# A change to a kernel

A Trainium2 kernel in Tile for eight cores. Each change is traced through the code before it is run; then its result is given, and at the end why.

## The inputs

From the reference program:

~~~python
kernel_name = 'mk_metaformer_d1_conv_nhwc512_r4_25d84a'
~~~

The reference program's inputs, by name, type and shape, before any split over the cores:

~~~text
x: bfloat16 [16, 16, 48, 128]
L0_conv_Wq: bfloat16 [128, 128]
L0_conv_Wk: bfloat16 [128, 128]
L0_conv_Wv: bfloat16 [128, 128]
L0_conv_Wo: bfloat16 [128, 128]
L0_conv_rel_pos_bias: bfloat16 [95, 8]
L0_conv_particle_rel_pos_bias: bfloat16 [31, 8]
L0_ffn_Wg: bfloat16 [128, 8]
L0_ffn_W1: bfloat16 [8, 128, 512]
L0_ffn_b1: bfloat16 [8, 512]
L0_ffn_W2: bfloat16 [8, 512, 128]
L0_ffn_b2: bfloat16 [8, 128]
~~~

## The kernel

This version passes the check below. Parts that the changes do not touch are left out, as marked.

~~~python
import math
import concourse.bass as bass
import concourse.tile as tile
from concourse import mybir
from concourse.masks import make_identity
BF = mybir.dt.bfloat16
F32 = mybir.dt.float32
ALU = mybir.AluOpType
ACTF = mybir.ActivationFunctionType
NB = 2
T, N, C = 48, 16, 128
L = T * N
TL, TG = 6, 8
NI = 12
MASK = -1.0e30
def input_shard_spec():
    return {"x": (("core_a", "core_b", "hbm"), None, None, None)}
def kernel(tc: tile.TileContext, ins: dict, outs: list) -> None:
    nc = tc.nc
    x, out = ins["x"], outs[0]
    Wq, Wk, Wv, Wo = (ins["L0_conv_" + n] for n in ("Wq", "Wk", "Wv", "Wo"))
    rel, prel = ins["L0_conv_rel_pos_bias"], ins["L0_conv_particle_rel_pos_bias"]
    Wg, W1, b1, W2, b2 = (ins["L0_ffn_" + n] for n in ("Wg", "W1", "b1", "W2", "b2"))
    from contextlib import ExitStack
    with ExitStack() as ctx:
        const = ctx.enter_context(tc.sbuf_pool(name="const", bufs=1))
        work = ctx.enter_context(tc.sbuf_pool(name="work", bufs=2))
        ppool = ctx.enter_context(tc.sbuf_pool(name="ppool", bufs=5))
        hpool = ctx.enter_context(tc.sbuf_pool(name="hpool", bufs=5))
        ps_big = ctx.enter_context(tc.psum_pool(name="ps_big", bufs=2))
        ps_acc = ctx.enter_context(tc.psum_pool(name="ps_acc", bufs=1))
        ps_m = ctx.enter_context(tc.psum_pool(name="ps_m", bufs=1))
        m_count = [0]
        m_tags = [["m0", "m1"]]
        def m_tile(shape, dtype, name):
            m_count[0] += 1
            return ps_m.tile(shape, dtype, name=name, tag=m_tags[0][m_count[0] % len(m_tags[0])])
        halves = [True]
        def mm(out, lhsT, rhs, start=True, stop=True):
            for c0 in ((0, 64) if halves[0] else (0,)):
                c = slice(c0, c0 + 64) if halves[0] else slice(0, 128)
                nc.tensor.matmul(out[c], lhsT=lhsT[:, c], rhs=rhs, start=start, stop=stop, skip_group_check=True)
        def tp(out, in_):
            for c0 in ((0, 64) if halves[0] else (0,)):
                c = slice(c0, c0 + 64) if halves[0] else slice(0, 128)
                nc.tensor.transpose(out[c], in_[:, c], ident[:])
        ET = mybir.EngineType
        ctx.enter_context(tc.manual_schedule(engines={ET.PE, ET.Activation, ET.DVE, ET.Pool}))
        X = const.tile([128, NB, L], BF, name="X")
        def load_x(eng, b):
            eng.dma_start(out=X[:, b, :], in_=x[b].rearrange("n (tg tl) c -> (n tg) (tl c)", tl=TL))
        wq = const.tile([128, 128], BF, name="wq")
        wk = const.tile([128, 128], BF, name="wk")
        wv = const.tile([128, 128], BF, name="wv")
        Tt = const.tile([128, T, 8], BF, name="Tt")
        Pt = const.tile([128, N, 8], BF, name="Pt")
        ra, pa = rel[:, :], prel[:, :]
        def load_tables(eng, h0):
            eng.dma_start(out=Tt[h0 + 16:h0 + 64].rearrange("p t h -> p (t h)"),
                          in_=bass.AP(ra.tensor, ra.offset, [[8, 48], [1, 384]]))
            eng.dma_start(out=Pt[h0:h0 + 16].rearrange("p t h -> p (t h)"),
                          in_=bass.AP(pa.tensor, pa.offset, [[8, 16], [1, 128]]))
        warm = const.tile([128, 512], BF, name="warm")
# ... lines 64 to 68 left out
        nc.sync.dma_start(out=wk[:], in_=Wk[:, :])
        nc.sync.dma_start(out=wq[:], in_=Wq[:, :])
        nc.sync.dma_start(out=wv[:], in_=Wv[:, :])
        load_tables(nc.sync, 0)
        load_x(nc.sync, 1)
        woa = const.tile([128, 2, 128], BF, name="woa")
        wg = const.tile([128, 8], BF, name="wg")
        b2r = const.tile([8, 128], BF, name="b2r")
        w1 = const.tile([128, 8, 512], BF, name="w1")
        w1raw = const.tile([128, 8, 512], BF, name="w1raw")
        w1last = const.tile([128, 8, 512], BF, name="w1last")
        w2 = const.tile([128, 32, 128], BF, name="w2")
        w1f = w1[:].rearrange("p e f -> p (e f)")
        def late_loads():
            for a in range(4):
                nc.sync.dma_start(out=woa[32 * a:32 * a + 16, :, :],
                                  in_=Wo[:, :].rearrange("(g a e) c -> a e g c", g=2, a=4)[a])
            nc.sync.dma_start(out=wg[:], in_=Wg[:, :])
            nc.sync.dma_start(out=b2r[:], in_=b2[:, :])
            wl = W1[:, 127, :]
            nc.sync.dma_start(out=w1last[:], in_=bass.AP(wl.tensor, wl.offset, [[0, 128], [128 * 512, 8], [1, 512]]))
            for e in range(0, 8, 4):
                nc.sync.dma_start(out=w1raw[:, e:e + 4, :], in_=W1[e:e + 4].rearrange("e d f -> d e f"))
            for e in range(0, 8, 4):
                nc.sync.dma_start(out=w2[:, 4 * e:4 * e + 16, :],
                                  in_=W2[e:e + 4].rearrange("e (i p) d -> p (e i) d", p=128))
        eps1 = const.tile([128, 1], F32, name="eps1")
        mhalf = const.tile([128, 6], F32, name="mhalf")
        ebase = const.tile([128, 6], F32, name="ebase")
        Et = const.tile([128, T], BF, name="Et")
        En = const.tile([128, N], BF, name="En")
        maskc = const.tile([128, 4], F32, name="maskc")
        sel4 = const.tile([128, 4], BF, name="sel4")
        onec = const.tile([128, 1], BF, name="onec")
# ... lines 103 to 107 left out
        ident = const.tile([128, 128], BF, name="ident")
        def half_consts(h0):
            hs = slice(h0, h0 + 64)
            nc.gpsimd.affine_select(out=Et[hs], in_=Et[hs], pattern=[[1, T]],
                                    compare_op=ALU.is_equal, fill=0.0, base=-63, channel_multiplier=1)
            nc.gpsimd.affine_select(out=En[hs], in_=En[hs], pattern=[[1, N]],
                                    compare_op=ALU.is_equal, fill=0.0, base=-15, channel_multiplier=1)
        def head_mask(h0):
            m = maskc[h0:h0 + 64]
            nc.gpsimd.affine_select(out=m, in_=m, pattern=[[-16, 4]],
                                    compare_op=ALU.is_ge, fill=0.0, base=0, channel_multiplier=1)
            nc.gpsimd.affine_select(out=m, in_=m, pattern=[[16, 4]],
                                    compare_op=ALU.is_ge, fill=0.0, base=15, channel_multiplier=-1)
        def causal(h0):
            hs = slice(h0, h0 + 64)
            nc.gpsimd.affine_select(out=Tt[hs], in_=Tt[hs], pattern=[[-1, T], [0, 8]],
                                    compare_op=ALU.is_ge, fill=MASK, base=63, channel_multiplier=-1)
        QA = [[const.tile([128, L], BF, name=f"qa{b}{g}") for g in range(2)] for b in range(NB)]
        KB = [[const.tile([128, 4, NI, 64], BF, name=f"kb{b}{g}") for g in range(2)] for b in range(NB)]
        VB = [const.tile([128, NI, 4, 64], BF, name=f"vb{b}") for b in range(NB)]
        qrows = [slice(0, 64), slice(64, 128)]
        brows = [slice(64, 128), slice(0, 64)]
        def onehot_rows(copy, g):
            r = brows[g]
            copy(out=QA[0][g][r].rearrange("p (t n) -> p t n", n=N),
                 in_=Et[r].unsqueeze(2).broadcast_to([64, T, N]))
            r = slice(r.start, r.start + 16)
            copy(out=QA[0][g][r].rearrange("p (t n) -> p t n", n=N),
                 in_=En[r].unsqueeze(1).broadcast_to([16, T, N]))
        def bias_rows(eng, g, i0, ni):
            r = brows[g]
            eng.tensor_tensor(
                out=KB[0][g][r, :, i0:i0 + ni, :].rearrange("p a i (tl n) -> p a (i tl) n", n=N),
                in0=Tt[r, 4 * i0:4 * (i0 + ni), 4 * g:4 * g + 4].rearrange("p t a -> p a t").unsqueeze(3).broadcast_to([64, 4, 4 * ni, N]),
                in1=Pt[r, :, 4 * g:4 * g + 4].rearrange("p n a -> p a n").unsqueeze(2).broadcast_to([64, 4, 4 * ni, N]),
                op=ALU.add)
        def vb_static(b, eng):
            eng.memset(VB[b][:], 0.0)
            for a2 in range(2):
                eng.memset(VB[b][64 * a2:64 * a2 + 64, :, :, 32 * a2 + 16:32 * a2 + 17], 1.0)
        def ln_stats(src, tg):
            st = work.tile([128, TL, 6], F32, name="st", tag="st" + tg)
            mv = work.tile([128, TL, 2], F32, name="mv", tag="mv" + tg)
            for tl in range(TL):
                nc.vector.bn_stats(out=st[:, tl, :], in_=src[:, tl, :])
            for tl in range(TL):
                nc.vector.bn_aggr(out=mv[:, tl, :], in_=st[:, tl, :])
            return mv
        def ln_rstd(mv, eps, tg):
            rs = work.tile([128, TL], F32, name="rs", tag="rs" + tg)
            ve = work.tile([128, TL], F32, name="ve", tag="ve" + tg)
            nc.vector.tensor_scalar(out=ve[:], in0=mv[:, :, 1], scalar1=eps, scalar2=None, op0=ALU.add)
            nc.gpsimd.tensor_tensor(out=rs[:], in0=ve[:], in1=mhalf[:], op=ALU.pow)
            return rs
        def ln_apply(src, dst, mv, rs):
            for tl in range(TL):
                nc.vector.tensor_scalar(out=dst[:, tl, :], in0=src[:, tl, :], scalar1=mv[:, tl, 0:1],
                                        scalar2=rs[:, tl:tl + 1], op0=ALU.subtract, op1=ALU.mult)
        def x_tok(b):
            return X[:, b, :].rearrange("p (tl c) -> p tl c", c=C)
        XT = [const.tile([128, L], BF, name=f"XT{b}") for b in range(NB)]
        kT = [const.tile([128, L], BF, name=f"kT{b}") for b in range(NB)]
        def make_xt(b, xn, after=None):
            pt = m_tile([128, TL, 128], BF, "pt")
            for tl in range(TL):
                tp(pt[:, tl, :], xn[:, tl, :])
            if after is not None:
                after()
            for h in range(2):
                nc.vector.tensor_copy(
                    XT[b][:].rearrange("c (tg tl n) -> c tl tg n", tl=TL, n=N)[:, :, 4 * h:4 * h + 4],
                    pt[:].rearrange("c tl (n tg) -> c tl tg n", n=N)[:, :, 4 * h:4 * h + 4])
        def proj(b, w, h, out=None):
            p = m_tile([128, 384], F32, "pj") if out is None else out
            mm(p, w, XT[b][:, 384 * h:384 * h + 384])
            return p
        def k_out(b, p, h, c0=0, c1=384):
            nc.vector.tensor_copy(kT[b][:, 384 * h + c0:384 * h + c1], p[:, c0:c1])
        def q_out(b, p, h, g, eng):
            r = qrows[g]
            o, i = QA[b][g][r, 384 * h:384 * h + 384], p[r]
            if eng is nc.scalar:
                nc.scalar.mul(out=o, in_=i, mul=0.25)
            else:
                nc.vector.tensor_scalar(out=o, in0=i, scalar1=0.25, scalar2=None, op0=ALU.mult)
        def k_blocks(b, g, i0, ni, engs=None):
            r = qrows[g]
            for ua in range(4):
                eng = engs[ua] if engs else nc.vector
                eng.tensor_scalar(out=KB[b][g][r, ua, i0:i0 + ni, :],
                                  in0=kT[b][r, 64 * i0:64 * (i0 + ni)].rearrange("p (i k) -> p i k", k=64),
                                  scalar1=maskc[r, ua:ua + 1], scalar2=None, op0=ALU.mult)
        def v_proj(b, i0):
            pv = m_tile([128, 6, 4, 16], F32, "pv")
            for i in range(6):
                for a2 in range(2):
                    nc.tensor.matmul(pv[64 * a2:64 * a2 + 64, i], lhsT=XT[b][:, 64 * (i0 + i):64 * (i0 + i) + 64],
                                     rhs=wv[:].rearrange("c (p a e) -> c a p e", a=2, e=16)[:, a2],
                                     start=(i == 0), stop=(i == 5), skip_group_check=True)
            for a2 in range(2):
                r = slice(64 * a2, 64 * a2 + 64)
                nc.vector.tensor_copy(VB[b][r, i0:i0 + 6, :, 32 * a2:32 * a2 + 16], pv[r])
        last_exp = [None]
        NOSYNC = mybir.DependencyInfo(mybir.DependencyClass.NoSync, mybir.DependencyReason.DATA)
# ... lines 212 to 222 left out
        first_k, last_k = {}, {}
        ptiles = []
        for t0 in range(0, total, 1024):
# ... lines 226 to 231 left out
        for tile_ in ptiles:
# ... lines 233 to 237 left out
        def s_step(b, g, tile_):
            t0, w, mine, _ = tile_
            S = ps_big.tile([128, 1024], F32, name="S", tag="big")
            P = ppool.tile([128, 1024], BF, name="P")
            for (p, n, i, u, q) in mine:
                for a2 in range(2):
                    rows = slice(64 * a2, 64 * a2 + 64)
                    nc.tensor.matmul(S[rows, p - t0:p - t0 + n], lhsT=KB[b][g][:, 2 * u + a2, i, :],
                                     rhs=QA[b][g][:, q:q + n], start=True, stop=True)
            last_exp[0] = nc.scalar.activation(out=P[:, :w], in_=S[:, :w], func=ACTF.Exp)
            return P
        def av_step(b, g, tile_, P, accs):
            t0, w, _, av = tile_
            for pc in av:
                p, n, i, u, q = pc
                hi = q >= 512
                q0 = q - 512 * hi
                nc.tensor.matmul(accs[hi][64 * u:64 * u + 64, q0:q0 + n], lhsT=VB[b][:, i, 2 * g + u, :],
                                 rhs=P[:, p - t0:p - t0 + n], start=first_k[(u, hi)] is pc,
                                 stop=last_k[(u, hi)] is pc, skip_group_check=True)
        YS = [[const.tile([128, L], BF, name=f"ys{b}{g}") for g in range(2)] for b in range(NB)]
        def attention_stream(order, stages):
            slots = [(b, g, j) for (b, g) in order for j in range(len(ptiles))]
            accs = {}
            pend = []
            acc = ps_acc.tile([128, 1024], F32, name="acc", tag="acc")
            def flush():
                b, g, j, P = pend.pop(0)
                if j == 0:
                    accs[(b, g)] = [acc[:, 0:512], acc[:, 512 + 256 * g:768 + 256 * g]]
                a = accs[(b, g)]
                av_step(b, g, ptiles[j], P, a)
                if j == lo_end:
                    nc.vector.tensor_copy(YS[b][g][:, 0:512], a[0])
                if j == len(ptiles) - 1:
                    nc.vector.tensor_copy(YS[b][g][:, 512:768], a[1])
            for k, (b, g, j) in enumerate(slots):
                P = s_step(b, g, ptiles[j])
                pend.append((b, g, j, P))
                if len(pend) > 2:
                    flush()
                for f in stages.get(k, ()):
                    f()
            while pend:
                flush()
        flag = const.tile([1, 1], mybir.dt.int32, name="flag")
        okc = const.tile([128, NB], F32, name="okc")
        okb = const.tile([128, NB], BF, name="okb")
        SAFE = float(NB * 48 * 128)
        def check(b, lt):
            lf = lt[:].rearrange("p g j a -> p (g j a)")
            ge = work.tile([128, 48], F32, name="ge")
            nc.vector.tensor_scalar(out=ge[:], in0=lf, scalar1=1e-25, scalar2=None, op0=ALU.is_ge)
            ok = work.tile([128, 48], F32, name="ok")
            nc.vector.scalar_tensor_tensor(out=ok[:], in0=lf, scalar=1e30, in1=ge[:],
                                           op0=ALU.is_le, op1=ALU.mult, accum_out=okc[:, b:b + 1])
            nc.vector.tensor_copy(okb[:, b:b + 1], okc[:, b:b + 1])
        def count_bad():
            pc = m_tile([1, 1], F32, "pc")
            for b in range(NB):
                nc.tensor.matmul(pc[:], lhsT=okb[:, b:b + 1], rhs=onec[:], start=(b == 0), stop=(b == NB - 1))
            nc.vector.tensor_scalar(out=flag[:], in0=pc[:], scalar1=-1.0, scalar2=SAFE, op0=ALU.mult, op1=ALU.add)
        selh = const.tile([4, 4, 64], BF, name="selh")
        def make_selh():
            nc.gpsimd.memset(selh[:], 1.0)
            nc.gpsimd.affine_select(out=selh[:], in_=selh[:], pattern=[[-1, 4], [0, 64]], compare_op=ALU.is_equal,
                                    fill=0.0, base=0, channel_multiplier=1)
        def attention_with_max(b):
            for g in range(2):
                mx = const.tile([128, 6, 4], F32, name="mx", tag="mx")
                nc.vector.memset(mx[:], -3.0e38)
                with tc.For_i(0, NI, 1) as i:
                    for j in range(6):
                        sp = m_tile([128, 4, 64], F32, "sp")
                        nc.tensor.matmul(sp[:], lhsT=QA[b][g][:, 128 * j:128 * j + 128],
                                         rhs=KB[b][g][:, :, bass.ds(i, 1), :].rearrange("p a i k -> p a (i k)"),
                                         start=True, stop=True)
                        m1 = work.tile([128, 4], F32, name="m1")
                        nc.vector.tensor_reduce(out=m1[:], in_=sp[:], axis=mybir.AxisListType.X, op=ALU.max)
                        nc.vector.tensor_tensor(out=mx[:, j, :], in0=mx[:, j, :], in1=m1[:], op=ALU.max)
                nm = work.tile([128, 6, 4], BF, name="nm")
                nc.vector.tensor_scalar(out=nm[:], in0=mx[:], scalar1=-1.0, scalar2=None, op0=ALU.mult)
                pn = m_tile([4, L], BF, "pn")
                for j in range(6):
                    nc.tensor.transpose(pn[:, 128 * j:128 * j + 128], nm[:, j, :], ident[:])
                nmt = const.tile([4, L], BF, name="nmt", tag="nmt")
                nc.vector.tensor_copy(nmt[:], pn[:])
                ya = const.tile([128, L], F32, name="ya", tag="ya")
                nc.vector.memset(ya[:], 0.0)
                with tc.For_i(0, NI, 1) as i:
                    kbi = work.tile([128, 4, 64], BF, name="kbi")
                    nc.vector.tensor_copy(kbi[:], KB[b][g][:, :, bass.ds(i, 1), :].rearrange("p a i k -> p a (i k)"))
                    vbi = work.tile([128, 4, 64], BF, name="vbi")
                    nc.vector.tensor_copy(vbi[:], VB[b][:, bass.ds(i, 1), :, :].rearrange("p i u k -> p (i u) k"))
                    for q0, q1 in ((0, 512), (512, L)):
                        acc = ps_acc.tile([128, 512], F32, name="gacc", tag="acc")
                        for u in range(2):
                            S = m_tile([128, 512], F32, "fS")
                            P = work.tile([128, 512], BF, name="fP")
                            for a2 in range(2):
                                rows = slice(64 * a2, 64 * a2 + 64)
                                nc.tensor.matmul(S[rows, 0:q1 - q0],
                                                 lhsT=kbi[:, 2 * u + a2, :],
                                                 rhs=QA[b][g][:, q0:q1], start=True, stop=False)
                                nc.tensor.matmul(S[rows, 0:q1 - q0], lhsT=selh[:, 2 * u + a2, :],
                                                 rhs=nmt[:, q0:q1], start=False, stop=True)
                            nc.scalar.activation(out=P[:, 0:q1 - q0], in_=S[:, 0:q1 - q0], func=ACTF.Exp)
                            nc.tensor.matmul(acc[64 * u:64 * u + 64, 0:q1 - q0],
                                             lhsT=vbi[:, 2 * g + u, :],
                                             rhs=P[:, 0:q1 - q0], start=True, stop=True, skip_group_check=True)
                        nc.vector.tensor_tensor(out=ya[:, q0:q1], in0=ya[:, q0:q1], in1=acc[:, 0:q1 - q0], op=ALU.add)
                nc.vector.tensor_copy(YS[b][g][:], ya[:])
        X1B = const.tile([128, NB, TL, C], F32, name="X1B")
        b2b = const.tile([128, 128], F32, name="b2b")
        two = const.tile([8, 128], BF, name="two")
        def b2_sum():
            pb2 = m_tile([128, 128], F32, "pb2")
            mm(pb2, two, b2r[:])
            nc.vector.tensor_copy(b2b[:], pb2[:])
        def fold_w1(e):
            nc.gpsimd.tensor_tensor(out=w1[:, e, :], in0=w1raw[:, e, :], in1=w1last[:, e, :], op=ALU.subtract)
            if e == 7:
                nc.sync.dma_start(out=w1[127:128], in_=b1[:, :].unsqueeze(0))
        tiles = [(b, tl) for b in range(NB) for tl in range(TL)]
        sizes = [4, 4, 2, 1, 1]
        chunks = [tiles[sum(sizes[:k]):sum(sizes[:k + 1])] for k in range(len(sizes))]
        WT = [const.tile([128, 2, n, 128], BF, name=f"wt{c}") for c, n in enumerate(sizes)]
        def post(b):
            lt = m_tile([128, 2, 6, 4], F32, "lt")
            for g in range(2):
                for j in range(6):
                    mm(lt[:, g, j, :], YS[b][g][:, 128 * j:128 * j + 128], sel4[:])
            check(b, lt)
            R = work.tile([128, 2, 6, 4], BF, name="R")
            with nc.allow_low_precision("softmax normalizer in bf16"):
                nc.vector.reciprocal(out=R[:], in_=lt[:])
            RX = work.tile([128, 2, 6, 4, 32], BF, name="RX")
            for g in range(2):
                nc.gpsimd.tensor_copy(RX[:, g], R[:, g].unsqueeze(3).broadcast_to([128, 6, 4, 32]))
            yield 3
            YN = [work.tile([128, L], BF, name=f"yn{g}") for g in range(2)]
            for g in range(2):
                for j0 in (0, 3):
                    rb = m_tile([128, 384], F32, "rb")
                    for j in range(3):
                        mm(rb[:, 128 * j:128 * j + 128], RX[:, g, j0 + j].rearrange("p a e -> p (a e)"), ident[:])
                    cs = slice(128 * j0, 128 * j0 + 384)
                    hv = lambda ap: ap.rearrange("p (tg tl n) -> p tg tl n", tl=TL, n=N)
                    nc.vector.tensor_tensor(
                        out=YN[g][:].rearrange("p (tl n tg) -> p tg tl n", tl=TL, n=N)[:, 4 * (j0 // 3):4 * (j0 // 3) + 4],
                        in0=hv(YS[b][g][:, cs]), in1=hv(rb[:]), op=ALU.mult)
                yield 1
            X1 = work.tile([128, TL, C], F32, name="X1")
            for t0 in (0, 3):
                po = m_tile([128, 3, C], F32, "po")
                for j in range(3):
                    for g in range(2):
                        mm(po[:, j, :], YN[g][:, 128 * (t0 + j):128 * (t0 + j) + 128], woa[:, g, :],
                           start=g == 0, stop=g == 1)
                nc.vector.tensor_tensor(out=X1[:, t0:t0 + 3, :],
                                        in0=X[:, b, :].rearrange("p (tl c) -> p tl c", c=C)[:, t0:t0 + 3, :],
                                        in1=po[:], op=ALU.add)
            yield 1
            mv = ln_stats(X1, "b")
            rs = ln_rstd(mv, 1e-5, "b")
            nc.gpsimd.tensor_tensor(out=X1B[:, b], in0=X1[:],
                                    in1=b2b[:].unsqueeze(1).broadcast_to([128, TL, C]), op=ALU.add)
            yield 3
            xn2 = work.tile([128, TL, C], BF, name="xn2")
# ... lines 407 to 411 left out
            XT2 = work.tile([128, TL, 128], BF, name="XT2")
# ... lines 413 to 417 left out
            m8 = work.tile([128, TL, 8], F32, name="m8")
            for tl in range(TL):
                nc.vector.max(out=m8[:, tl, :], in_=pg[:, tl, :])
            d = work.tile([128, TL], F32, name="d")
            nc.vector.tensor_tensor(out=d[:], in0=m8[:, :, 1], in1=m8[:, :, 0], op=ALU.subtract)
            e = work.tile([128, TL], F32, name="e")
# ... lines 424 to 429 left out
            pp = work.tile([128, 2, TL], F32, name="pp")
# ... lines 431 to 433 left out
            wx = work.tile([128, 2, TL, C], BF, name="wx")
            nc.gpsimd.memset(wx[:, :, :, 127:128], 1.0)
            for c, ch in enumerate(chunks):
# ... lines 437 to 451 left out
                yield 1
        def stepper(gen):
            wait = [0]
            def step():
                if wait[0] > 0:
                    wait[0] -= 1
                if wait[0] == 0:
                    wait[0] = next(gen, 10 ** 9)
            return step
        def out_chunk(c, acc):
            ch, nt = chunks[c], sizes[c]
            runs = []
            for j, (b, tl) in enumerate(ch):
                if runs and runs[-1][1] == b:
                    runs[-1][3] += 1
                else:
                    runs.append([j, b, tl, 1])
            O = const.tile([128, nt, C], BF, name=f"O{c}")
            for j, b, tl, n in runs:
                nc.vector.tensor_tensor(out=O[:, j:j + n, :], in0=acc[:, j:j + n, :],
                                        in1=X1B[:, b, tl:tl + n, :], op=ALU.add)
            every = const.tile([128, 8, nt, C], BF, name=f"every{c}")
            ev = every[:].rearrange("p r j c -> p r (j c)")
            with tc.collective(replica_groups=[list(range(8))], shared_outs=[every[:]], sems=1) as cc:
                (recv,) = cc.sems
                cc.remote_dma_broadcast_einops(ev, O[:].rearrange("p j c -> p (j c)"), remote_sem=recv, repeat="R p f -> S p R f")
                cc.wait_inc(recv, 16, acquire=[every[:]])
            for j, b, tl, n in runs:
                ov = out[:, :, :, :].rearrange("(r b) n (tg tl) c -> b (n tg) r tl c", b=2, tl=TL)[b]
                nc.sync.dma_start(out=ov[:, :, tl:tl + n, :].rearrange("p r tl c -> p r (tl c)"),
                                  in_=every[:, :, j:j + n, :].rearrange("p r j c -> p r (j c)"))
        K_CHECK = 5
        def ffn_stream(pre_check, at_check, fallback, stages):
            units = []
            for c, nt in enumerate(sizes):
                nh = 4 // nt
                units += [(c, h0, nh) for h0 in range(0, 32, nh)]
            accs = {}
            pend = []
            def front(k, c, h0, nh, H):
                nt = sizes[c]
                pool, tag = (ps_acc, "acc") if k % 3 == 2 else (ps_big, "big")
                G = pool.tile([128, nh, 2, nt * 128], F32, name="G", tag=tag)
                wv_ = WT[c][:].rearrange("p k j t -> p (k j t)")
                for h in range(nh):
                    gv = G[:, h].rearrange("p k t -> p (k t)")
                    for q in range(0, 256 * nt, 512):
                        q1 = min(q + 512, 256 * nt)
                        nc.tensor.matmul(gv[:, q:q1], lhsT=w1f[:, 128 * (h0 + h):128 * (h0 + h) + 128],
                                         rhs=wv_[:, q:q1], start=True, stop=True, skip_group_check=True)
                return nc.scalar.activation(out=H[:], in_=G[:], func=ACTF.Gelu)
            def back(k, c, h0, nh, H):
                nt = sizes[c]
                acc = accs[c]
                HS = hpool.tile([128, nh, nt * 128], BF, name="HS", tag="HS")
                nc.vector.tensor_tensor(out=HS[:], in0=H[:, :, 0, :], in1=H[:, :, 1, :], op=ALU.add)
                for h in range(nh):
                    for j in range(nt):
                        ht = h0 + h
                        nc.tensor.matmul(acc[:, j, :], lhsT=HS[:, h, 128 * j:128 * j + 128], rhs=w2[:, ht, :],
                                         start=(ht == 0 and j == 0), stop=(ht == 31 and j == nt - 1), skip_group_check=True)
            def new_h(c, nh):
                return hpool.tile([128, nh, 2, sizes[c] * 128], BF, name="H", tag="H")
            def flush():
                k, c, h0, nh, H = pend.pop(0)
                if h0 == 0:
                    accs[c] = ps_m.tile([128, sizes[c], 128], F32, name="facc", tag="m1" if c in (0, 1, 3) else "m0")
                back(k, c, h0, nh, H)
                if h0 + nh == 32:
                    out_chunk(c, accs[c])
            for k, (c, h0, nh) in enumerate(units):
                H = new_h(c, nh)
                gi = front(k, c, h0, nh, H)
                if k == 0:
                    tc.add_manual_dep(gi.ins, last_exp[0].ins.name, NOSYNC, reason="one table switch")
                pend.append((k, c, h0, nh, H))
                if len(pend) > 3:
                    flush()
                if k < len(pre_check):
                    pre_check[k]()
                if k == K_CHECK:
                    def redo():
                        n_back = k + 1 - len(pend)
                        for c2, h2, nh2 in units[:n_back]:
                            H2 = new_h(c2, nh2)
                            front(0, c2, h2, nh2, H2)
                            back(0, c2, h2, nh2, H2)
                        for p_ in pend:
                            front(0, *p_[1:])
                    fallback(redo)
                elif k > K_CHECK:
                    stages()
            while pend:
                flush()
        junk = work.tile([128, 2], F32, name="junk")
        nc.scalar.activation(out=junk[:, 0:1], in_=eps1[:], func=ACTF.Sqrt)
        nc.gpsimd.memset(ident[:], 1.0)
        nc.gpsimd.affine_select(out=ident[:], in_=ident[:], pattern=[[-1, 128]], compare_op=ALU.is_equal,
# ... lines 550 to 554 left out
        bias_rows(nc.gpsimd, 0, 2, 2)
        head_mask(64)
        causal(0)
        fill_ps = ps_acc.tile([128, 512], F32, name="fill", tag="acc")
        def warm_up(k, n=512):
            for _ in range(k):
                nc.tensor.matmul(fill_ps[:, 0:n], lhsT=warm[:, 0:128], rhs=warm[:, 0:n], start=True, stop=True)
        warm_up(12)
        vb_static(0, nc.vector)
        onehot_rows(nc.scalar.copy, 0)
        onehot_rows(nc.scalar.copy, 1)
        mv0 = ln_stats(x_tok(0), "a")
        sd0 = work.tile([128, TL], F32, name="sd0")
        nc.scalar.activation(out=sd0[:], in_=mv0[:, :, 1], func=ACTF.Sqrt, bias=eps1[:, 0:1])
        nc.scalar.activation(out=junk[:, 1:2], in_=eps1[:], func=ACTF.Exp)
        bias_rows(nc.vector, 0, 0, 2)
        rs0 = work.tile([128, TL], F32, name="rs0")
        nc.vector.reciprocal(out=rs0[:], in_=sd0[:])
        nm0 = work.tile([128, TL], F32, name="nm0")
        nc.vector.scalar_tensor_tensor(out=nm0[:], in0=mv0[:, :, 0], scalar=-1.0, in1=rs0[:], op0=ALU.mult, op1=ALU.mult)
        xn0 = work.tile([128, TL, C], BF, name="xn", tag="xn")
        for tl in range(TL):
            if tl % 2:
                nc.scalar.activation(out=xn0[:, tl, :], in_=x_tok(0)[:, tl, :], func=ACTF.Identity,
                                     scale=rs0[:, tl:tl + 1], bias=nm0[:, tl:tl + 1])
            else:
                nc.vector.tensor_scalar(out=xn0[:, tl, :], in0=x_tok(0)[:, tl, :], scalar1=mv0[:, tl, 0:1],
                                        scalar2=rs0[:, tl:tl + 1], op0=ALU.subtract, op1=ALU.mult)
        make_xt(0, xn0, after=lambda: warm_up(2, 256))
        pq = ps_big.tile([128, 2, 512], F32, name="pq", tag="big")
        pq0, pq1 = pq[:, 0, 0:384], pq[:, 1, 0:384]
        pk0 = proj(0, wk, 0)
        proj(0, wq, 0, out=pq0)
        proj(0, wq, 1, out=pq1)
        pk1 = proj(0, wk, 1)
        warm_up(4)
        k_out(0, pk0, 0, 0, 128)
        q_out(0, pq0, 0, 0, nc.scalar)
        q_out(0, pq1, 1, 0, nc.scalar)
        k_blocks(0, 0, 0, 2)
        k_out(0, pk0, 0, 128, 384)
        bias_rows(nc.gpsimd, 0, 4, 3)
        bias_rows(nc.gpsimd, 0, 7, 3)
# ... lines 598 to 611 left out
        def b1_xn():
            xn = work.tile([128, TL, C], BF, name="xn", tag="xn")
            ln_apply(x_tok(1), xn, st["mv"], st["rs"])
            st["xn"] = xn
        def b1_stats():
            mv = ln_stats(x_tok(1), "a")
            st.update(mv=mv, rs=ln_rstd(mv, 1e-6, "a"))
        def b1_q(h):
            p = proj(1, wq, h)
            for g in range(2):
                q_out(1, p, h, g, nc.vector)
        step0 = stepper(post(0))
        slots = {
            0: [lambda: k_blocks(0, 0, 2, 4), lambda: q_out(0, pq0, 0, 1, nc.vector), lambda: q_out(0, pq1, 1, 1, nc.vector)],
            1: [lambda: v_proj(0, 0)],
            2: [lambda: k_out(0, pk1, 1), lambda: k_blocks(0, 0, 6, 6)],
            3: [lambda: v_proj(0, 6)],
            4: [lambda: bias_rows(nc.vector, 1, 0, 3), lambda: bias_rows(nc.vector, 1, 3, 3)],
            5: [lambda: k_blocks(0, 1, 0, 12)],
            6: [static_b1, b1_stats],
# ... lines 632 to 638 left out
            19: [lambda: v_proj(1, 6)],
            21: [lambda: k_blocks(1, 1, 0, 12), b2_sum],
        }
        for e in range(8):
            slots.setdefault(8 + e, []).append(lambda e=e: fold_w1(e))
        for k in range(23, 40):
            slots.setdefault(k, []).append(step0)
        attention_stream([(0, 0), (0, 1), (1, 0), (1, 1)], slots)
        for _ in range(12):
            step0()
        halves[0] = False
        m_tags[0] = ["m0"]
        def fallback(redo):
            bad = nc.values_load(flag[0:1, 0:1], min_val=0, max_val=int(SAFE))
            with tc.If(bad > 0, preferred_fallthrough_block=False):
                for b in range(NB):
                    attention_with_max(b)
                for _ in post(0):
                    pass
                redo()
        def check1():
            lt = m_tile([128, 2, 6, 4], F32, "lt")
            for g in range(2):
                for j in range(6):
                    nc.tensor.matmul(lt[:, g, j, :], lhsT=YS[1][g][:, 128 * j:128 * j + 128], rhs=sel4[:],
                                     start=(g == 0 and j == 0), stop=(g == 1 and j == 5), skip_group_check=True)
            check(1, lt)
        ffn_stream([lambda: None, check1, lambda: None, count_bad], None, fallback, stepper(post(1)))
~~~

## The check

Each version is built for the chip and then run in the instruction-level simulator with its race detector on. The run must end, and the outputs must be finite and agree with the reference within bounds. A version can fail by a data race, a semaphore race, a deadlock, NaN or inf, wrong values, a read of memory that it has not written, or a refusal by the build. The simulator fills memory that was never written with NaN and refuses most reads of bytes that still belong to an earlier tile. Tile gives a tile its slot at its first write; tiles of one tag take their slots in the order in which the code first writes them, while other ready work may be reordered; a deadlock over slots is found when the kernel is built. The race detector takes semaphore waits and drains, with what follows from them, as order. Queue order serves between TensorE's matmuls and transposes, except in the row-tile case below; on another engine it does not order a compute instruction's write after an earlier compute instruction's read, whatever the distance. It also counts as data races, when nothing orders them, two engines on one PSUM bank and 32-partition quadrant, reads included; two matmuls from different row tiles of one tiling mode into one bank and quadrant; and two Pool instructions in which different Q7 cores both read or both write the same 16 partitions, the cores being counted from each operand's start partition. A wait on an engine's compute instruction covers its earlier compute instructions. Most reads of SBUF or PSUM bytes last written under another tensor's name are refused, padding included.

## Change 1, to the kernel above

~~~diff
--- before.py
+++ after.py
@@ -26,9 +26,8 @@
         const = ctx.enter_context(tc.sbuf_pool(name="const", bufs=1))
         work = ctx.enter_context(tc.sbuf_pool(name="work", bufs=2))
         ppool = ctx.enter_context(tc.sbuf_pool(name="ppool", bufs=5))
-        hpool = ctx.enter_context(tc.sbuf_pool(name="hpool", bufs=5))
+        hpool = ctx.enter_context(tc.sbuf_pool(name="hpool", bufs=4))
         ps_big = ctx.enter_context(tc.psum_pool(name="ps_big", bufs=2))
-        ps_acc = ctx.enter_context(tc.psum_pool(name="ps_acc", bufs=1))
         ps_m = ctx.enter_context(tc.psum_pool(name="ps_m", bufs=1))
         m_count = [0]
         m_tags = [["m0", "m1"]]
@@ -48,7 +47,7 @@
         ctx.enter_context(tc.manual_schedule(engines={ET.PE, ET.Activation, ET.DVE, ET.Pool}))
         X = const.tile([128, NB, L], BF, name="X")
         def load_x(eng, b):
-            eng.dma_start(out=X[:, b, :], in_=x[b].rearrange("n (tg tl) c -> (n tg) (tl c)", tl=TL))
+            eng.dma_start(out=X[:, b, :], in_=x[b].rearrange("n (tg tl) c -> tg n (tl c)", tl=TL))
         wq = const.tile([128, 128], BF, name="wq")
         wk = const.tile([128, 128], BF, name="wk")
         wv = const.tile([128, 128], BF, name="wv")
@@ -71,6 +70,7 @@
         nc.sync.dma_start(out=wv[:], in_=Wv[:, :])
         load_tables(nc.sync, 0)
         load_x(nc.sync, 1)
+        XR = const.tile([128, NB, L], BF, name="XR")
         woa = const.tile([128, 2, 128], BF, name="woa")
         wg = const.tile([128, 8], BF, name="wg")
         b2r = const.tile([8, 128], BF, name="b2r")
@@ -85,6 +85,8 @@
                                   in_=Wo[:, :].rearrange("(g a e) c -> a e g c", g=2, a=4)[a])
             nc.sync.dma_start(out=wg[:], in_=Wg[:, :])
             nc.sync.dma_start(out=b2r[:], in_=b2[:, :])
+            for b in range(NB):
+                nc.sync.dma_start(out=XR[:, b, :], in_=x[b].rearrange("n (tg tl) c -> (n tg) (tl c)", tl=TL))
             wl = W1[:, 127, :]
             nc.sync.dma_start(out=w1last[:], in_=bass.AP(wl.tensor, wl.offset, [[0, 128], [128 * 512, 8], [1, 512]]))
             for e in range(0, 8, 4):
@@ -176,7 +178,7 @@
             for h in range(2):
                 nc.vector.tensor_copy(
                     XT[b][:].rearrange("c (tg tl n) -> c tl tg n", tl=TL, n=N)[:, :, 4 * h:4 * h + 4],
-                    pt[:].rearrange("c tl (n tg) -> c tl tg n", n=N)[:, :, 4 * h:4 * h + 4])
+                    pt[:].rearrange("c tl (tg n) -> c tl tg n", n=N)[:, :, 4 * h:4 * h + 4])
         def proj(b, w, h, out=None):
             p = m_tile([128, 384], F32, "pj") if out is None else out
             mm(p, w, XT[b][:, 384 * h:384 * h + 384])
@@ -246,31 +248,35 @@
                                      rhs=QA[b][g][:, q:q + n], start=True, stop=True)
             last_exp[0] = nc.scalar.activation(out=P[:, :w], in_=S[:, :w], func=ACTF.Exp)
             return P
-        def av_step(b, g, tile_, P, accs):
+        def av_step(b, g, tile_, P, accs, hi_out):
             t0, w, _, av = tile_
             for pc in av:
                 p, n, i, u, q = pc
                 hi = q >= 512
                 q0 = q - 512 * hi
-                nc.tensor.matmul(accs[hi][64 * u:64 * u + 64, q0:q0 + n], lhsT=VB[b][:, i, 2 * g + u, :],
-                                 rhs=P[:, p - t0:p - t0 + n], start=first_k[(u, hi)] is pc,
-                                 stop=last_k[(u, hi)] is pc, skip_group_check=True)
+                m = nc.tensor.matmul(accs[hi][64 * u:64 * u + 64, q0:q0 + n], lhsT=VB[b][:, i, 2 * g + u, :],
+                                     rhs=P[:, p - t0:p - t0 + n], start=first_k[(u, hi)] is pc,
+                                     stop=last_k[(u, hi)] is pc, skip_group_check=True)
+                for o in hi_out if hi else ():
+                    tc.declare_no_dep(m.ins, o, reason="the other half of the bank")
         YS = [[const.tile([128, L], BF, name=f"ys{b}{g}") for g in range(2)] for b in range(NB)]
-        def attention_stream(order, stages):
+        def attention_stream(order, stages, ps_acc):
             slots = [(b, g, j) for (b, g) in order for j in range(len(ptiles))]
             accs = {}
             pend = []
-            acc = ps_acc.tile([128, 1024], F32, name="acc", tag="acc")
+            accH = ps_acc.tile([128, 512], F32, name="accH", tag="accH")
+            hi_out = []
             def flush():
                 b, g, j, P = pend.pop(0)
                 if j == 0:
-                    accs[(b, g)] = [acc[:, 0:512], acc[:, 512 + 256 * g:768 + 256 * g]]
+                    accs[(b, g)] = [ps_acc.tile([128, 512], F32, name="accL", tag="accL")[:],
+                                    accH[:, 256 * g:256 * g + 256]]
                 a = accs[(b, g)]
-                av_step(b, g, ptiles[j], P, a)
+                av_step(b, g, ptiles[j], P, a, hi_out)
                 if j == lo_end:
                     nc.vector.tensor_copy(YS[b][g][:, 0:512], a[0])
                 if j == len(ptiles) - 1:
-                    nc.vector.tensor_copy(YS[b][g][:, 512:768], a[1])
+                    hi_out[:] = [nc.vector.tensor_copy(YS[b][g][:, 512:768], a[1]).ins]
             for k, (b, g, j) in enumerate(slots):
                 P = s_step(b, g, ptiles[j])
                 pend.append((b, g, j, P))
@@ -302,7 +308,7 @@
             nc.gpsimd.memset(selh[:], 1.0)
             nc.gpsimd.affine_select(out=selh[:], in_=selh[:], pattern=[[-1, 4], [0, 64]], compare_op=ALU.is_equal,
                                     fill=0.0, base=0, channel_multiplier=1)
-        def attention_with_max(b):
+        def attention_with_max(b, ps_g):
             for g in range(2):
                 mx = const.tile([128, 6, 4], F32, name="mx", tag="mx")
                 nc.vector.memset(mx[:], -3.0e38)
@@ -330,7 +336,7 @@
                     vbi = work.tile([128, 4, 64], BF, name="vbi")
                     nc.vector.tensor_copy(vbi[:], VB[b][:, bass.ds(i, 1), :, :].rearrange("p i u k -> p (i u) k"))
                     for q0, q1 in ((0, 512), (512, L)):
-                        acc = ps_acc.tile([128, 512], F32, name="gacc", tag="acc")
+                        acc = ps_g.tile([128, 512], F32, name="gacc", tag="g")
                         for u in range(2):
                             S = m_tile([128, 512], F32, "fS")
                             P = work.tile([128, 512], BF, name="fP")
@@ -362,7 +368,9 @@
         sizes = [4, 4, 2, 1, 1]
         chunks = [tiles[sum(sizes[:k]):sum(sizes[:k + 1])] for k in range(len(sizes))]
         WT = [const.tile([128, 2, n, 128], BF, name=f"wt{c}") for c, n in enumerate(sizes)]
-        def post(b):
+        RXs = [const.tile([128, 2, 6, 4, 32], BF, name=f"rx{b}") for b in range(NB)]
+        def normalizers(b):
+            RX = RXs[b]
             lt = m_tile([128, 2, 6, 4], F32, "lt")
             for g in range(2):
                 for j in range(6):
@@ -371,10 +379,13 @@
             R = work.tile([128, 2, 6, 4], BF, name="R")
             with nc.allow_low_precision("softmax normalizer in bf16"):
                 nc.vector.reciprocal(out=R[:], in_=lt[:])
-            RX = work.tile([128, 2, 6, 4, 32], BF, name="RX")
             for g in range(2):
                 nc.gpsimd.tensor_copy(RX[:, g], R[:, g].unsqueeze(3).broadcast_to([128, 6, 4, 32]))
-            yield 3
+            return RX
+        def post(b, RX=None):
+            if RX is None:
+                RX = normalizers(b)
+                yield 3
             YN = [work.tile([128, L], BF, name=f"yn{g}") for g in range(2)]
             for g in range(2):
                 for j0 in (0, 3):
@@ -386,7 +397,8 @@
                     nc.vector.tensor_tensor(
                         out=YN[g][:].rearrange("p (tl n tg) -> p tg tl n", tl=TL, n=N)[:, 4 * (j0 // 3):4 * (j0 // 3) + 4],
                         in0=hv(YS[b][g][:, cs]), in1=hv(rb[:]), op=ALU.mult)
-                yield 1
+                    if b == 1 or j0 == 3:
+                        yield 1
             X1 = work.tile([128, TL, C], F32, name="X1")
             for t0 in (0, 3):
                 po = m_tile([128, 3, C], F32, "po")
@@ -395,9 +407,10 @@
                         mm(po[:, j, :], YN[g][:, 128 * (t0 + j):128 * (t0 + j) + 128], woa[:, g, :],
                            start=g == 0, stop=g == 1)
                 nc.vector.tensor_tensor(out=X1[:, t0:t0 + 3, :],
-                                        in0=X[:, b, :].rearrange("p (tl c) -> p tl c", c=C)[:, t0:t0 + 3, :],
+                                        in0=XR[:, b, :].rearrange("p (tl c) -> p tl c", c=C)[:, t0:t0 + 3, :],
                                         in1=po[:], op=ALU.add)
-            yield 1
+                if b == 1 or t0 == 3:
+                    yield 1
             mv = ln_stats(X1, "b")
             rs = ln_rstd(mv, 1e-5, "b")
             nc.gpsimd.tensor_tensor(out=X1B[:, b], in0=X1[:],
@@ -480,17 +493,18 @@
                 ov = out[:, :, :, :].rearrange("(r b) n (tg tl) c -> b (n tg) r tl c", b=2, tl=TL)[b]
                 nc.sync.dma_start(out=ov[:, :, tl:tl + n, :].rearrange("p r tl c -> p r (tl c)"),
                                   in_=every[:, :, j:j + n, :].rearrange("p r j c -> p r (j c)"))
-        K_CHECK = 5
-        def ffn_stream(pre_check, at_check, fallback, stages):
+        K_CHECK = 4
+        def ffn_stream(pre_check, fallback, stages, ps_g):
             units = []
             for c, nt in enumerate(sizes):
                 nh = 4 // nt
                 units += [(c, h0, nh) for h0 in range(0, 32, nh)]
             accs = {}
-            pend = []
-            def front(k, c, h0, nh, H):
+            Hs, HSs = {}, {}
+            def front(k, slot):
+                c, h0, nh = units[k]
                 nt = sizes[c]
-                pool, tag = (ps_acc, "acc") if k % 3 == 2 else (ps_big, "big")
+                pool, tag = (ps_g, "g") if slot % 3 == 2 else (ps_big, "big")
                 G = pool.tile([128, nh, 2, nt * 128], F32, name="G", tag=tag)
                 wv_ = WT[c][:].rearrange("p k j t -> p (k j t)")
                 for h in range(nh):
@@ -499,50 +513,55 @@
                         q1 = min(q + 512, 256 * nt)
                         nc.tensor.matmul(gv[:, q:q1], lhsT=w1f[:, 128 * (h0 + h):128 * (h0 + h) + 128],
                                          rhs=wv_[:, q:q1], start=True, stop=True, skip_group_check=True)
-                return nc.scalar.activation(out=H[:], in_=G[:], func=ACTF.Gelu)
-            def back(k, c, h0, nh, H):
+                return nc.scalar.activation(out=Hs[k][:], in_=G[:], func=ACTF.Gelu)
+            def middle(k):
+                nc.vector.tensor_tensor(out=HSs[k][:], in0=Hs[k][:, :, 0, :], in1=Hs[k][:, :, 1, :], op=ALU.add)
+            def back(k):
+                c, h0, nh = units[k]
                 nt = sizes[c]
-                acc = accs[c]
-                HS = hpool.tile([128, nh, nt * 128], BF, name="HS", tag="HS")
-                nc.vector.tensor_tensor(out=HS[:], in0=H[:, :, 0, :], in1=H[:, :, 1, :], op=ALU.add)
                 for h in range(nh):
                     for j in range(nt):
                         ht = h0 + h
-                        nc.tensor.matmul(acc[:, j, :], lhsT=HS[:, h, 128 * j:128 * j + 128], rhs=w2[:, ht, :],
+                        nc.tensor.matmul(accs[c][:, j, :], lhsT=HSs[k][:, h, 128 * j:128 * j + 128], rhs=w2[:, ht, :],
                                          start=(ht == 0 and j == 0), stop=(ht == 31 and j == nt - 1), skip_group_check=True)
-            def new_h(c, nh):
+            def tile_h(k):
+                c, h0, nh = units[k]
                 return hpool.tile([128, nh, 2, sizes[c] * 128], BF, name="H", tag="H")
-            def flush():
-                k, c, h0, nh, H = pend.pop(0)
-                if h0 == 0:
-                    accs[c] = ps_m.tile([128, sizes[c], 128], F32, name="facc", tag="m1" if c in (0, 1, 3) else "m0")
-                back(k, c, h0, nh, H)
-                if h0 + nh == 32:
-                    out_chunk(c, accs[c])
-            for k, (c, h0, nh) in enumerate(units):
-                H = new_h(c, nh)
-                gi = front(k, c, h0, nh, H)
-                if k == 0:
-                    tc.add_manual_dep(gi.ins, last_exp[0].ins.name, NOSYNC, reason="one table switch")
-                pend.append((k, c, h0, nh, H))
-                if len(pend) > 3:
-                    flush()
+            def tile_hs(k):
+                c, h0, nh = units[k]
+                return hpool.tile([128, nh, sizes[c] * 128], BF, name="HS", tag="HS")
+            n = len(units)
+            for k in range(n + 3):
+                if k < n:
+                    Hs[k] = tile_h(k)
+                    gi = front(k, k)
+                    if k == 0:
+                        tc.add_manual_dep(gi.ins, last_exp[0].ins.name, NOSYNC, reason="one table switch")
+                if 0 <= k - 2 < n:
+                    HSs[k - 2] = tile_hs(k - 2)
+                    middle(k - 2)
+                if 0 <= k - 3 < n:
+                    c, h0, nh = units[k - 3]
+                    if h0 == 0:
+                        accs[c] = ps_m.tile([128, sizes[c], 128], F32, name="facc", tag="m1" if c in (0, 1, 3) else "m0")
+                    back(k - 3)
+                    if h0 + nh == 32:
+                        out_chunk(c, accs[c])
                 if k < len(pre_check):
                     pre_check[k]()
                 if k == K_CHECK:
                     def redo():
-                        n_back = k + 1 - len(pend)
-                        for c2, h2, nh2 in units[:n_back]:
-                            H2 = new_h(c2, nh2)
-                            front(0, c2, h2, nh2, H2)
-                            back(0, c2, h2, nh2, H2)
-                        for p_ in pend:
-                            front(0, *p_[1:])
+                        for q in range(k + 1):
+                            if q <= k - 3:
+                                Hs[q], HSs[q] = tile_h(q), tile_hs(q)
+                            front(q, 0)
+                            if q <= k - 2:
+                                middle(q)
+                            if q <= k - 3:
+                                back(q)
                     fallback(redo)
                 elif k > K_CHECK:
                     stages()
-            while pend:
-                flush()
         junk = work.tile([128, 2], F32, name="junk")
         nc.scalar.activation(out=junk[:, 0:1], in_=eps1[:], func=ACTF.Sqrt)
         nc.gpsimd.memset(ident[:], 1.0)
@@ -555,18 +574,19 @@
         bias_rows(nc.gpsimd, 0, 2, 2)
         head_mask(64)
         causal(0)
-        fill_ps = ps_acc.tile([128, 512], F32, name="fill", tag="acc")
-        def warm_up(k, n=512):
+        att = tc.psum_pool(name="ps_acc", bufs=1)
+        ps_acc = att.__enter__()
+        fill_ps = ps_acc.tile([128, 256], F32, name="fill", tag="accH")
+        def warm_up(k, n=256):
             for _ in range(k):
                 nc.tensor.matmul(fill_ps[:, 0:n], lhsT=warm[:, 0:128], rhs=warm[:, 0:n], start=True, stop=True)
-        warm_up(12)
+        warm_up(24)
         vb_static(0, nc.vector)
         onehot_rows(nc.scalar.copy, 0)
         onehot_rows(nc.scalar.copy, 1)
         mv0 = ln_stats(x_tok(0), "a")
         sd0 = work.tile([128, TL], F32, name="sd0")
         nc.scalar.activation(out=sd0[:], in_=mv0[:, :, 1], func=ACTF.Sqrt, bias=eps1[:, 0:1])
-        nc.scalar.activation(out=junk[:, 1:2], in_=eps1[:], func=ACTF.Exp)
         bias_rows(nc.vector, 0, 0, 2)
         rs0 = work.tile([128, TL], F32, name="rs0")
         nc.vector.reciprocal(out=rs0[:], in_=sd0[:])
@@ -574,23 +594,25 @@
         nc.vector.scalar_tensor_tensor(out=nm0[:], in0=mv0[:, :, 0], scalar=-1.0, in1=rs0[:], op0=ALU.mult, op1=ALU.mult)
         xn0 = work.tile([128, TL, C], BF, name="xn", tag="xn")
         for tl in range(TL):
-            if tl % 2:
+            if tl in (2, 5):
                 nc.scalar.activation(out=xn0[:, tl, :], in_=x_tok(0)[:, tl, :], func=ACTF.Identity,
                                      scale=rs0[:, tl:tl + 1], bias=nm0[:, tl:tl + 1])
             else:
                 nc.vector.tensor_scalar(out=xn0[:, tl, :], in0=x_tok(0)[:, tl, :], scalar1=mv0[:, tl, 0:1],
                                         scalar2=rs0[:, tl:tl + 1], op0=ALU.subtract, op1=ALU.mult)
-        make_xt(0, xn0, after=lambda: warm_up(2, 256))
-        pq = ps_big.tile([128, 2, 512], F32, name="pq", tag="big")
-        pq0, pq1 = pq[:, 0, 0:384], pq[:, 1, 0:384]
+        nc.scalar.activation(out=junk[:, 1:2], in_=eps1[:], func=ACTF.Exp)
+        make_xt(0, xn0, after=lambda: warm_up(1))
+        pq0 = ps_acc.tile([128, 384], F32, name="pq0", tag="accL")
+        pq1 = ps_big.tile([128, 384], F32, name="pq1", tag="big")
         pk0 = proj(0, wk, 0)
         proj(0, wq, 0, out=pq0)
         proj(0, wq, 1, out=pq1)
         pk1 = proj(0, wk, 1)
-        warm_up(4)
+        warm_up(2)
         k_out(0, pk0, 0, 0, 128)
         q_out(0, pq0, 0, 0, nc.scalar)
         q_out(0, pq1, 1, 0, nc.scalar)
+        q_out(0, pq1, 1, 1, nc.scalar)
         k_blocks(0, 0, 0, 2)
         k_out(0, pk0, 0, 128, 384)
         bias_rows(nc.gpsimd, 0, 4, 3)
@@ -622,7 +644,7 @@
                 q_out(1, p, h, g, nc.vector)
         step0 = stepper(post(0))
         slots = {
-            0: [lambda: k_blocks(0, 0, 2, 4), lambda: q_out(0, pq0, 0, 1, nc.vector), lambda: q_out(0, pq1, 1, 1, nc.vector)],
+            0: [lambda: k_blocks(0, 0, 2, 4), lambda: q_out(0, pq0, 0, 1, nc.vector)],
             1: [lambda: v_proj(0, 0)],
             2: [lambda: k_out(0, pk1, 1), lambda: k_blocks(0, 0, 6, 6)],
             3: [lambda: v_proj(0, 6)],
@@ -641,26 +663,22 @@
         }
         for e in range(8):
             slots.setdefault(8 + e, []).append(lambda e=e: fold_w1(e))
-        for k in range(23, 40):
+        for k in range(22, 40):
             slots.setdefault(k, []).append(step0)
-        attention_stream([(0, 0), (0, 1), (1, 0), (1, 1)], slots)
+        attention_stream([(0, 0), (0, 1), (1, 0), (1, 1)], slots, ps_acc)
+        att.__exit__(None, None, None)
         for _ in range(12):
             step0()
         halves[0] = False
         m_tags[0] = ["m0"]
+        ps_g = ctx.enter_context(tc.psum_pool(name="ps_g", bufs=1))
         def fallback(redo):
             bad = nc.values_load(flag[0:1, 0:1], min_val=0, max_val=int(SAFE))
             with tc.If(bad > 0, preferred_fallthrough_block=False):
                 for b in range(NB):
-                    attention_with_max(b)
+                    attention_with_max(b, ps_g)
                 for _ in post(0):
                     pass
+                normalizers(1)
                 redo()
-        def check1():
-            lt = m_tile([128, 2, 6, 4], F32, "lt")
-            for g in range(2):
-                for j in range(6):
-                    nc.tensor.matmul(lt[:, g, j, :], lhsT=YS[1][g][:, 128 * j:128 * j + 128], rhs=sel4[:],
-                                     start=(g == 0 and j == 0), stop=(g == 1 and j == 5), skip_group_check=True)
-            check(1, lt)
-        ffn_stream([lambda: None, check1, lambda: None, count_bad], None, fallback, stepper(post(1)))
+        ffn_stream([lambda: None, lambda: normalizers(1), count_bad], fallback, stepper(post(1, RXs[1])), ps_g)
~~~

### Trace

**1. The diff in order.**
- `hpool` goes from 5 to 4 bufs, and the early `ps_acc` pool is dropped.
- `load_x` takes partition order (tg n), and `make_xt` reads `pt` as "(tg n)". New `XR` [128, 2, 768] BF keeps (n tg) order for `post`.
- `av_step` calls `declare_no_dep` on hi matmuls. `acc` splits into `accL` and `accH`.
- `gacc` moves to `ps_g`. `RXs` become const tiles, filled by `normalizers`. `post` yields differently.
- `ffn_stream` becomes front/middle/back; K_CHECK is 4; `redo` is rewritten.
- In the prologue: fill goes to accH, pq0 to accL, pq1 to big, and the Exp preload moves later.
- `att.__exit__` comes before `ps_g`. `check1` is removed; `normalizers(1)` takes its place.

**2. Space.** SBUF: H is 2048 B and HS 1024 B, so one buf fewer frees 3072 B. XR adds 2*768*2 = 3072 B. Two const RX of 3072 B replace two work bufs of 3072 B. The net change is zero.
PSUM: big 2 x 2 banks, m0 and m1 2, accL and accH 2, which makes 8. After the exit, tag "g" holds G of 1024 fp32, 2 banks: 8 again. `ps_acc` opens last of the pools and closes first.

**3. The x layout.** Does the token order survive? After the load, partition 16*tg + n holds token (n, tg, tl). `pt[:].rearrange("c tl (tg n) -> c tl tg n")` undoes just that, and XT keeps (tg tl n). LN works per partition.
YN is arranged "p (tl n tg)", so `po` has rows (n tg); adding X would now be wrong, but the changed line reads `XR[:, b, :]`, which is loaded as (n tg). XR is written in `late_loads` before w1last, w1raw and w2; its call is not printed, but it supplies `woa`, which `po` also needs.
The load pairs a [128, 768] destination with an [8, 16, 768] source: equal element counts and matching row order, with SBUF partitions still in dim 0. Whether the builder accepts unequal ranks is not shown; this remains a small risk of H.

**4. `accH` and the dropped dependency.** accH is one bank. The last hi copy reads `accH[:, 256*g...]` on VectorE while the next pass's hi matmuls write the other half: same bank, same quadrants. The Trainium skill's PSUM page says disjoint columns still collide, so an order must come from elsewhere.
The four passes have 64*78*2 = 9984 columns each, 10 tiles; lo has 64*36*2 = 4608. If lo comes first, as `lo_end` suggests, hi begins in j = 4. Flush lags by two slots.
- Pass 0 copies hi at k = 11; pass 1's hi matmuls come at k = 16.
- Pass 1 copies at 21; pass 2's hi comes at 26.
- Pass 2 copies at 31; pass 3's hi comes at 36.

**5. Is each gap ordered?**
Second gap: `step0` at k = 22 enters `normalizers(0)`, whose matmuls read `YS[b][g][:, 128 * j:128 * j + 128]` for g = 1, j = 4, 5. That is the copy's output, so TensorE waits on that copy, and later matmuls follow in TensorE order. Closed.
Third gap: post(0) yields 3 at k = 22, runs at 25, 26, 27, 28 (yield 3) and resumes at 31 after the flush. It then makes xn2, XT2, pg, and `nc.vector.max` on pg. WT later depends on VectorE work after the copy. The exact TensorE waits are in left-out lines.
First gap: the b1 chain (xn, transposes, k and q projections) occupies left-out slots between 7 and 18. VectorE evacuates its projections into two alternating m tags, so reuse of a tag makes TensorE wait on VectorE; a wait covers its earlier copy. Which slots is unseen. This is the riskiest point, probable rather than proved.

**6. Accumulation bits.** Pass 1's hi `start` clears the whole bank over its quadrants. The other half is finished by then, and a copy reads data, not bits. u = 0 and u = 1 occupy rows 0-63 and 64-127, separate quadrants. The bits left by fill are cleared by the first hi `start`. In accL, a new tile per pass starts the same way.

**7. Prologue tiles.** accL is first written as pq0; its last read is `q_out(0, pq0, 0, 1, nc.vector)` at slot 0. The first accL accumulator is written at k = 2, so no cycle arises. pq1 takes one big slot; both its readers are ScalarE instructions before S of slot 0. Fill's last write, `warm_up(2)`, precedes accH's first write. `q_out` to rows 64-127 from p[r] is partition-aligned and legal for ScalarE.

**8. H slots in `redo`.** With 4 slots, does the redo deadlock? At k = 4, H0 to H4 have been written, H4 in H0's slot. H2, H3 and H4 are used again in `redo`, so only H1's slot is free. q = 0 takes it; front, middle, back run, and middle(0) is its last read. q = 1 then needs one slot: H0' has been freed.
A rotating allocator would give q = 1 the slot of H2 and never finish. The earlier code with 5 bufs would have had its third redo tile (index 8) land on H3, still pending, under the same rotation; Tile allocates from a free pool, so that reading is rejected. HS: only HS2 stays live, 3 slots serve HS0' and HS1'.

**9. `redo` values.** Before the check, back has run for units 0 and 1 and middle for 0 to 2. `q <= k - 3` gives 0, 1 and `q <= k - 2` gives 0 to 2: equal. back(0) has ht = 0, so facc restarts. Units 3 and 4 get only front, and middle(3) follows at k = 5.

**10. Flag and RX.** `normalizers(1)` runs at k = 1 and writes okb column 1 through `check`; `count_bad` at k = 2; `values_load` at k = 4. post(1) starts at k = 5 and reads RXs[1], written at k = 1 and again in the If. Its m_tiles use m0, while facc of chunk 0 uses m1. Chunk 1's front is at k = 32; post(1) reaches its mv step at k = 11 and resumes at 14, leaving room for WT[1].

**11. `ps_g` after exit.** The first G in tag "g" is at k = 2, over banks of accL and accH. Their readers are tracked VectorE copies, and `normalizers(1)` at k = 1 has already made TensorE wait for YS[1][1].

**12. Weighing.** No certain fault was found. The riskiest new access is the hi matmul in the bank of the previous hi copy; the lt matmuls on YS close one gap, and the b1 and post chains should close the others, with a data race as the runner-up. The load's unequal ranks come next. The forecast is a pass.

Verdict before the run: it passes the check (chance of passing: 66 in 100).

### Result

The version failed with a data race.

~~~text
concourse.bass_interp.WorkerRaceCondition: Worker process crashed during simulation: 1 (exit code 1), 2 (exit code 1), 3 (exit code 1), 4 (exit code 1), 5 (exit code 1), 6 (exit code 1), 7 (exit code 1), 8 (exit code 1)
Worker 1 raised bass_rust.PsumBankConflict: PSUM bank conflict (core 0): DVE READ(accH_335) and the earlier PE WRITE(accH_335) both use PSUM bank 6, partitions 0-31, and nothing orders them: the earlier instruction is PE instruction #490 and engine DVE is only synchronized with PE instructions through #464. Two engines may not access one 2048-byte PSUM bank within the same 32-partition quadrant at the same time, reads included and whether or not their bytes overlap (here partitions 0-63 on PE and 0-127 on DVE): the bank is one single-ported RAM per partition and the hardware does not arbitrate [cut]
Prior Instruction I-634 :  PE Matmult out=[dt.float32@accH_335_set+256:[[512, 64], [1, 256]]] in=[dt.bfloat16@P_577_set+512:[[1024, 128], [1, 256]], dt.bfloat16@vb0_166_set+128:[[3072, 128], [1, 64]]] start_tensor_calc=True stop_tensor_calc=False tile_size=(128, 64) tile_position=(0, 0) ldweights=False  layer=timed_kernel
Current Instruction I-616 : DVE TensorCopy wait:S[PE_88]>=232 out=[dt.bfloat16@ys00_172_set+512:[[768, 128], [1, 256]]] in=[dt.float32@accH_335_set:[[512, 128], [1, 256]]]  update:S[DVE_88]++1 layer=timed_kernel
Prior Instruction Traceback:
File "kernel.py", line 668, in kernel
attention_stream([(0, 0), (0, 1), (1, 0), (1, 1)], slots, ps_acc)
File "kernel.py", line 284, in attention_stream
flush()
~~~

## Why change 1 failed

Another version passed the same check. Against the failing version (the hunks that bear on the fault; one other is left out):

~~~diff
--- before.py
+++ after.py
@@ -248,39 +248,35 @@
                                      rhs=QA[b][g][:, q:q + n], start=True, stop=True)
             last_exp[0] = nc.scalar.activation(out=P[:, :w], in_=S[:, :w], func=ACTF.Exp)
             return P
-        def av_step(b, g, tile_, P, accs, hi_out):
+        def av_step(b, g, tile_, P, accs):
             t0, w, _, av = tile_
             for pc in av:
                 p, n, i, u, q = pc
                 hi = q >= 512
                 q0 = q - 512 * hi
-                m = nc.tensor.matmul(accs[hi][64 * u:64 * u + 64, q0:q0 + n], lhsT=VB[b][:, i, 2 * g + u, :],
+                nc.tensor.matmul(accs[hi][64 * u:64 * u + 64, q0:q0 + n], lhsT=VB[b][:, i, 2 * g + u, :],
                                      rhs=P[:, p - t0:p - t0 + n], start=first_k[(u, hi)] is pc,
                                      stop=last_k[(u, hi)] is pc, skip_group_check=True)
-                for o in hi_out if hi else ():
-                    tc.declare_no_dep(m.ins, o, reason="the other half of the bank")
         YS = [[const.tile([128, L], BF, name=f"ys{b}{g}") for g in range(2)] for b in range(NB)]
         def attention_stream(order, stages, ps_acc):
             slots = [(b, g, j) for (b, g) in order for j in range(len(ptiles))]
             accs = {}
             pend = []
-            accH = ps_acc.tile([128, 512], F32, name="accH", tag="accH")
-            hi_out = []
             def flush():
                 b, g, j, P = pend.pop(0)
                 if j == 0:
                     accs[(b, g)] = [ps_acc.tile([128, 512], F32, name="accL", tag="accL")[:],
-                                    accH[:, 256 * g:256 * g + 256]]
+                                    ps_acc.tile([128, 256], F32, name="accH", tag="accH")[:]]
                 a = accs[(b, g)]
-                av_step(b, g, ptiles[j], P, a, hi_out)
+                av_step(b, g, ptiles[j], P, a)
                 if j == lo_end:
                     nc.vector.tensor_copy(YS[b][g][:, 0:512], a[0])
                 if j == len(ptiles) - 1:
-                    hi_out[:] = [nc.vector.tensor_copy(YS[b][g][:, 512:768], a[1]).ins]
+                    nc.vector.tensor_copy(YS[b][g][:, 512:768], a[1])
             for k, (b, g, j) in enumerate(slots):
                 P = s_step(b, g, ptiles[j])
                 pend.append((b, g, j, P))
-                if len(pend) > 2:
+                while len(pend) > 2 and not (pend[0][2] == 0 and len(pend) == 3 and k > 3):
                     flush()
                 for f in stages.get(k, ()):
                     f()
~~~

The deciding rule is in the message and on the Trainium skill's PSUM page: two engines may not be in one bank and quadrant unordered, even on disjoint bytes. `accH` is one bank split by g. The DVE side is pass (0, 0)'s copy into `ys00`, reading `accH` from column 0. The PE side is pass (0, 1)'s first hi matmul, since `vb0_166_set+128` is i = 0, 2g + u = 2, writing at +256.

The copy comes first in program order and waits only for its own matmuls. Tile would make the later matmul wait for it, but `tc.declare_no_dep(m.ins, o, ...)` deletes that edge, because `hi_out` holds exactly that copy. PE ran on to #490 while DVE was still short of the copy, with DVE synchronized only through #464.

The repair removes the `declare_no_dep` loop and allocates an `accH` tile per pass under one tag with `bufs=1`, so the first hi write waits until the copy has released the slot. That is a cure. The altered flush condition likely only hides the wait.

The original kernel shared the bank too, but without `declare_no_dep`, so Tile's tracking protected it. On a chip the two accesses can overlap in time, and the PSUM page reports `PSUM_COLLISION` and wrong data for colliding reads.

The trace in hindsight. Step 5 went wrong, on figures from step 4. It named this pair, then called the first gap "probable rather than proved" and let a pass rest on m-tag reuse in left-out slots. The explicit `declare_no_dep` put the burden on showing a PE wait between copy and matmul; no printed line supplies one.

Step 4's "pass 1's hi matmuls come at k = 16" is likely false. Five S tiles need at least 20 matmuls and four flushed tiles at least 8, yet #464 to #490 is 26. Hi likely starts in j = 0, flushed at k = 12, one slot after the copy; the repair's `pend[0][2] == 0` delay fits that.

Then step 5's "Closed" fails too: pass 2's j = 0 is flushed at k = 22 before that slot's `step0`. Step 12 inherits this. The load's unequal ranks were no fault: the failing version built, and no printed hunk of the repair touches `load_x`.

To carry over. Where a change declares away the dependency between a PSUM evacuation and matmuls in the other half of the same bank, find a printed wait that puts the copy before the first such matmul. Slot distance and a wait that may lie in unseen stages do not supply one.
